# A change to a kernel

A Trainium2 kernel in raw Bass. Each change is traced through the code before it is run; then its result is given, and at the end why.

## The inputs

From the reference program:

~~~python
kernel_name = 'mk_decoder_postln_d1_seqx_r2_44c2c3'
~~~

The reference program's inputs, by name, type and shape:

~~~text
x: float32 [2, 1024, 512]
ctx_1024: float32 [2, 2048, 512]
L0_attn_Wq: float32 [512, 512]
L0_attn_bq: float32 [512]
L0_attn_Wk: float32 [512, 512]
L0_attn_bk: float32 [512]
L0_attn_Wv: float32 [512, 512]
L0_attn_bv: float32 [512]
L0_attn_Wo: float32 [512, 512]
L0_attn_bo: float32 [512]
L0_xattn_wq: float32 [512, 512]
L0_xattn_wk: float32 [512, 512]
L0_xattn_wv: float32 [512, 512]
L0_xattn_wo: float32 [512, 512]
L0_xattn_bo: float32 [512]
L0_ffn_router_w: float32 [512, 8]
L0_ffn_router_b: float32 [8]
L0_ffn_w1: float32 [8, 512, 1024]
L0_ffn_b1: float32 [8, 1024]
L0_ffn_w2: float32 [8, 1024, 512]
L0_ffn_b2: float32 [8, 512]
~~~

## The kernel

This version passes the check below. Parts that the changes do not touch are left out, as marked.

~~~python
import itertools
import numpy as np
from contextlib import ExitStack
import concourse.bass as bass
from concourse import mybir
F32 = mybir.dt.float32
F32R = mybir.dt.float32r
I32 = mybir.dt.int32
U32 = mybir.dt.uint32
ALU = mybir.AluOpType
ACT = mybir.ActivationFunctionType
AX = mybir.AxisListType
P = 128
B, T, M, D = 2, 1024, 2048, 512
H, DH = 16, 32
HG = P // DH
NG = H // HG
# ... lines 18 to 20 left out
MT = M // P
# ... lines 22 to 24 left out
MCH = M // HALF
E, F, TOPK = 8, 1024, 2
NF = F // P
CAP = -(-5 * NTOK * TOPK // (4 * E))
NS = CAP // P
SLOTS = E * CAP
COLS = E * NS
# ... lines 32 to 48 left out
VT = MT // VQ
# ... lines 50 to 54 left out
        self.sem, self.value = sem, 0
class Signal:
    def __init__(self, on, by=1):
        self.on, self.sem, self.by, self.at = on, on.sem, by, {}
# ... lines 59 to 68 left out
    def wait_ge(self, sem, value):
        if self.seen.get(id(sem), 0) < value:
            self.seen[id(sem)] = value
            self.engine.wait_ge(sem, value)
class Steps:
    def __init__(self, engine, sem):
        self.engine, self.sem, self.value = engine, sem, 0
# ... lines 76 to 88 left out
def program(nc, t):
    ctx = ExitStack()
    with ctx:
        def signal(name, by=1):
            return Signal(Semaphore(ctx.enter_context(nc.semaphore(name))), by)
        def signals(name, n, by=1):
            return [signal(f"{name}{i}", by) for i in range(n)]
# ... lines 96 to 102 left out
        v_rows = nc.dram_tensor("v_rows", (B, NG, P, MT, P), F32).ap()
# ... lines 104 to 138 left out
        v_grp = put("v_grp", [P, MT, P])
        probs = [[put(f"probs_{name}{i}", [P, HG, HALF]) for i in range(n)] for name, n in (("sum", 3), ("add", 3))]
# ... lines 141 to 162 left out
        before = put("before", [P, HT + 1, E])
# ... lines 164 to 199 left out
        w_raw = {"v": put("wv_raw", [P, NC, D]), "q": put("wq_raw", [P, NC, D]), "k": raw[1],
                 "ck": k_half, "cv": Shelf(nc, v_half_at)("xwv_raw", [P, NC, D])}
        w_parts["ck"], w_parts["cv"] = w_parts["k"], w_parts["v"]
        put = Shelf(nc, loop_base)
        w1_raw, w1_hi = put("w1_raw", [P, NC, F]), put("w1_hi", [P, NC, F], F32R)
        w2_raw = put("w2_raw", [P, NF, D])
        w2_hi, w2_lo = (put(f"w2_{n}", [P, NF, D], F32R) for n in ("hi", "lo"))
        xe_hi, xe_lo = (put(f"xe_{n}", [P, NC, CAP], F32R) for n in ("hi", "lo"))
        xg = [put(f"xg{i}", [P, D]) for i in range(2)]
        assert put.at <= context_base
        put = Shelf(nc, context_base)
        w1_lo = put("w1_lo", [P, NC, F], F32R)
        hid_hi = put("hid_hi", [P, NF, CAP], F32R)
        xg += [put(f"xg{i}", [P, D]) for i in range(2, NS)]
        b1c = put("b1c", [P, E, NF])
        assert put.at <= tail_base
        put = Shelf(nc, tail_base)
        hid_lo = put("hid_lo", [P, NF, CAP], F32R)
        hid = [put(f"hid{i}", [P, CAP]) for i in range(2)]
        eo = [put(f"eo{i}", [P, D]) for i in range(EO)]
        b2s = [put(f"b2s{i}", [P, D]) for i in range(2)]
        yf = Shelf(nc, loop_base)("y_final", [P, B * NT, D])
        chunks = [t["x_t"][b][:, h * HALF:(h + 1) * HALF] for b in range(B) for h in range(NH)] + \
                 [t["ctx_t"][b][:, c * HALF:(c + 1) * HALF] for b in range(B) for c in range(MCH)]
        groups = [(b, g) for b in range(B) for g in range(NG)]
        turns = [(n, h) for n in range(NG) for h in range(NH)] + \
                [(n, h) for h in range(NH) for n in range(NG, B * NG)]
        turn_of = {key: turn for turn, key in enumerate(turns)}
        stays = [n for i, (n, _) in enumerate(turns) if not i or turns[i - 1][0] != n]
        stay_of = list(itertools.accumulate(int(i > 0 and turns[i - 1][0] != n) for i, (n, _) in enumerate(turns)))
        last_of = {stay: turn for turn, stay in enumerate(stay_of)}
        first_of = {stay: last_of[stay - 1] + 1 if stay else 0 for stay in last_of}
        LAST = len(turns) - 1
        HALF_TURN = MT // 2
        def by_vector(t, s):
            return t == LAST or t == LAST - 1 and s >= HALF_TURN
        def chunk_of(b, mc):
            return B * NH + b * MCH + mc
        const_in = signal("const_in", 13 * 16)
        scratch_init = signal("scratch_init", 2 * 16)
        x_first, wk_first = signals("x_first", NC, 16), signals("wk_first", NC, 16)
        bias_in = signal("bias_in", 5 * 16)
        w_in = {n: signal(f"w{n}_in", 16) for n in ("v", "q", "o", "xq", "ck", "cv")}
        chunk_in = signals("chunk_in", 2, 16)
        ones_out = signal("ones_out", 32)
        x_in, x1_out = signals("x_in", NH, 16), signals("x1_out", NH, 16)
        part_out, v_out = signals("part_out", 2, 32), signals("v_out", 2, 16)
        ones_set = signal("ones_set")
        chunk_hi, weight_hi = signals_on("sources_hi", 2)
        chunk_lo, weight_lo = signals_on("sources_lo", 2)
        x_biased = signal("x_biased", HT)
        keys_summed, values_summed, queries_summed, kv_summed = signals_on("projections_summed", 4)
        keys_biased, keys_below, values_done, keys_done = signals_on("keys_values_done", 4)
        keys_exp, queries_above = signals_on("features_ready", 2)
        queries_below, queries_done = signals_on("queries_done", 2)
        kv_added, kv_masked = signals_on("kv_done", 2)
        heads_summed, heads_scaled = signal("heads_summed"), signal("heads_scaled")
        att_turned, att_t_done = signal("att_turned"), signal("att_t_done")
        projected, row_added = signal("projected"), signal("row_added")
        x1_done, x1_biased = signal("x1_done"), signal("x1_biased", HT)
        x1_turned, x1_t_done = signal("x1_turned"), signal("x1_t_done")
        xq_summed, x1_logits_summed = signals_on("x1_products", 2)
        ctx_k_summed = signal("ctx_k_summed")
        part_hi, part_lo = signal("part_hi"), signal("part_lo")
        ctx_v_summed, ctx_v_copied = signal("ctx_v_summed"), signal("ctx_v_copied")
        k_in = [signals(f"k_in{i}_", MCH, 48) for i in range(2)]
        q_in = signals("q_in", PLACES, 64)
        v_in = signals("v_in", VQ, 16)
        shift_in = signals("shift_in", PLACES, 32)
        ones_in, xwo_in, y_in = signals("ones_in", 2, 64), signal("xwo_in", 5 * 16), signals("y_in", NH, 16)
        parts_in = signal("parts_in", 16)
        max_scored, max_taken = signal("max_scored"), signal("max_taken")
        top_taken, inverted = signals_on("tops_inverses", 2)
        top_hi, shift_copied = signals_on("shift_parts", 2)
        shift_turned = signal("shift_turned")
        scored, exp_done = signal("scored"), signal("exp_done")
        num_summed, num_copied = signal("num_summed"), signal("num_copied")
        pair_added, divided, top_lo = signals_on("pool_done", 3)
        last_pair_added = signal("last_pair_added")
        den_summed, den_copied = signal("den_summed"), signal("den_copied")
        counts_zero, folded = signals_on("fold_done", 2)
        folds_summed, folds_turned = signals_on("folds_summed", 2)
        fold_copied, parts_copied = signals_on("parts_copied", 2)
        xo_summed, xo_added = signal("xo_summed"), signal("xo_added")
        shift_ready, x2_done = signal("shift_ready"), signal("x2_done")
        router_exp = signal("router_exp")
        parts_summed, logits_summed, ranks_summed, table_summed = signals_on("router_summed", 4)
        logits_done, logits_shifted, chosen_ready, before_ready, ranks_taken, hot_ready, table_added = \
            signals_on("routing_done", 7)
        x2_out = signals("x2_out", NH, 32)
        w1_in, w2_in, b2_in = signal("w1_in", 16), signal("w2_in", 16), signals("b2_in", 2, 16)
        b1_in = signal("b1_in", 16)
        tok_ready = signal("tok_ready")
        xg_in = signals("xg_in", NS, 16)
        xe_turned, xe_split_hi, xe_split = signal("xe_turned"), signal("xe_split_hi"), signal("xe_split")
        w1_split_hi, w2_split_hi = signals_on("experts_hi", 2)
        w1_split, w2_split = signals_on("experts_split", 2)
        up_summed, hid_done = signal("up_summed"), signal("hid_done")
        hid_split_hi, hid_split = signal("hid_split_hi"), signal("hid_split")
        down_summed, eo_biased, eo_ready = signal("down_summed"), signal("eo_biased"), signal("eo_ready")
        y_added = signal("y_added", 16)
        yf_in = signals("yf_in", 4, 16)
        final_shift, final_done = signal("final_shift"), signal("final_done")
        out_done = signals("out_done", 2, 16)
        pe_step, dve_step = (ctx.enter_context(nc.semaphore(n)) for n in ("pe_step", "dve_step"))
        signals_of = {
            "load_consts": lambda: (const_in, scratch_init),
            "load_bias": lambda: (bias_in,),
            "load_first": lambda c: (x_first[c], wk_first[c]),
            "load_weight": lambda n: (w_in[n],),
            "load_chunk": lambda m: (chunk_in[m % 2],),
            "fill_ones": lambda: (ones_set,),
            "store_ones": lambda: (ones_out,),
            "split_chunk": lambda m, c: (chunk_hi, chunk_lo),
            "split_weight": lambda n, c: (weight_hi, weight_lo),
            "fetch_x": lambda b, h: (x_in[h], x_biased),
            "keys": lambda m, n: (keys_summed, keys_biased, keys_below, keys_exp),
            "values": lambda m, n: (values_summed, values_done, keys_done),
            "queries": lambda m, g: (queries_summed, queries_below, queries_above, queries_done),
            "kv": lambda m, g: (kv_summed, kv_added),
            "mask_kv": lambda b: (kv_masked,),
            "heads": lambda b, n, p: (heads_summed, heads_scaled),
            "turn_heads": lambda b, n: (att_turned, att_t_done),
            "project": lambda b, n: (projected, row_added),
            "norm1": lambda b, h: (x1_done,),
            "store_x1": lambda b, h: (x1_biased, x1_out[h]),
            "turn_x1": lambda b, h, k: (x1_turned, x1_t_done),
            "x1_logits": lambda b, h: (x1_logits_summed, part_hi, part_out[part_slot["x1_logits", b, h]]),
            "xq": lambda b, h, g: (xq_summed, part_hi, part_lo, part_out[part_slot["xq", b, h, g]]),
            "ctx_k": lambda b, mc, u: (ctx_k_summed, part_hi, part_lo, part_out[part_slot["ctx_k", b, mc, u]]),
            "ctx_v": lambda b, mc, u: (ctx_v_summed, ctx_v_copied, v_out[u % 2]),
            "load_k": lambda stay, c: (k_in[stay % 2][c],),
            "load_q": lambda t: (q_in[t % PLACES],),
            "load_v": lambda stay, c: (v_in[c],),
            "one_rows": lambda i: (ones_in[i],),
            "load_xwo": lambda: (xwo_in,),
            "zero_counts": lambda: (counts_zero,),
            "fold": lambda: (folds_summed, fold_copied),
            "fold_turn": lambda: (folds_turned, folded),
            "max": lambda t, mc, k, j: (max_scored, max_taken),
            "shift_high": lambda t: (top_taken, top_hi),
            "shift_low": lambda t: (top_lo,),
            "shift": lambda t: (shift_turned, shift_copied),
            "load_shift": lambda t: (shift_in[t % PLACES],),
            "score": lambda t, s, j: (scored, exp_done),
            "num": lambda t, s: (num_summed,),
            "copy_num": lambda t: (num_copied,),
            "add_pair": lambda t, s: (last_pair_added if by_vector(t, s) else pair_added,),
            "den": lambda t, s: (den_summed,),
            "copy_den": lambda t: (den_copied,),
            "invert": lambda t, q: (inverted,),
            "divide": lambda t, k: (divided,),
            "fetch_rows": lambda b, h: (y_in[h],),
            "rows": lambda b, h, k, part: (xo_summed, xo_added),
            "row_shift": lambda b, h: (shift_ready,),
            "x2": lambda b, h, k: (x2_done,),
            "store_x2": lambda b, h: (x2_out[h],),
            "fetch_parts": lambda b, h: (parts_in,),
            "parts": lambda b, h: (parts_summed, parts_copied),
            "logits": lambda b, h: (logits_summed, logits_done),
            "route_top": lambda b, h: (logits_shifted, router_exp),
            "route_counts": lambda b, h: (chosen_ready, before_ready),
            "ranks": lambda b, h: (ranks_summed, ranks_taken),
            "hot": lambda b, h, k: (hot_ready,),
            "table": lambda b, h: (table_summed, table_added),
            "fetch_w1": lambda e: (w1_in,),
            "fetch_w2": lambda e: (w2_in,),
            "fetch_b1": lambda: (b1_in,),
            "fetch_b2": lambda e: (b2_in[e % 2],),
            "tokens": lambda: (tok_ready,),
            "gather": lambda e, i: (xg_in[i],),
            "turn_xe": lambda e, i: (xe_turned, xe_split_hi, xe_split),
            "split_w1": lambda e, c: (w1_split_hi, w1_split),
            "split_w2": lambda e, f: (w2_split_hi, w2_split),
            "up": lambda e, f: (up_summed, hid_done, hid_split_hi, hid_split),
            "down": lambda e, i: (down_summed, eo_biased, eo_ready, y_added),
            "fetch_y": lambda q: (yf_in[q],),
            "final": lambda q: (final_shift, final_done, out_done[q % 2]),
        }
        emptied_by = {
            "keys": keys_biased, "values": values_done, "queries": queries_above, "kv": kv_added,
            "heads": heads_scaled, "turn_heads": att_t_done, "project": row_added, "turn_x1": x1_t_done,
            "xq": part_lo, "ctx_k": part_lo, "ctx_v": ctx_v_copied, "max": max_taken, "shift": shift_copied,
            "score": exp_done, "num": num_copied, "den": den_copied, "rows": xo_added, "fold": fold_copied,
# ... lines 384 to 406 left out
        class Ring:
            def __init__(self, *banks):
                self.banks, self.turn = banks, 0
            def next(self):
                self.turn += 1
                return self.banks[(self.turn - 1) % len(self.banks)]
# ... lines 413 to 652 left out
        def denominators(until):
            while pending and pending[0][0] <= until:
# ... lines 655 to 658 left out
                if s == MT - 1:
# ... lines 660 to 694 left out
        context_end = [x.now() for x in (*part_out, *v_out, ctx_k_summed, ctx_v_summed, part_hi, part_lo, ctx_v_copied,
                                         max_taken, shift_copied)]
        def loads_after_scores(t, s):
# ... lines 698 to 700 left out
            if s == MT - 1:
# ... lines 702 to 731 left out
        for turn, (n, h) in enumerate(turns):
            b, g = groups[n]
            stay = stay_of[turn]
            for s in range(0, MT, 2):
                following = (turn, s + 2) if s + 2 < MT else (turn + 1, 0)
                end = turn == LAST and s == MT - 2
                if (turn, s) == (LAST - 1, HALF_TURN):
# ... lines 739 to 750 left out
                if not busy or turn >= LAST - 2:
                    side(WITH_PE)
                due_shifts(clock)
                if following[0] < len(turns):
                    loads_after_scores(following[0], following[1] + 1)
                if s == 0:
                    take_bank(("num", turn), NUM)
                if turn == LAST and s == 0:
                    do("fetch_w1", 0)
                if turn == LAST and s in (4, 6):
                    do("split_w1", 0, s // 2 - 2)
                if end:
                    pending.append((clock, turn, s + 1))
                    denominators(clock)
                do("num", turn, s)
                do("num", turn, s + 1)
                if s == MT - 2:
                    do("copy_num", turn)
                if turn == last_of[stay] and (s + 2) % VT == 0:
                    load_v(stay + 1, s // VT)
                denominators(clock)
                postponed(clock)
                if not end:
                    do("add_pair", turn, s + 1)
                    pending.append((clock + 1, turn, s + 1))
                invert(4 if turn == LAST else (0, 2, 2)[s // 2] if s < 6 else 1, 1)
                if g == NG - 2 and s == 2:
                    start_side(fetch_rows(b, h))
                if (turn, s) == (1, 0):
                    start_side(fold_weights())
                clock += 1
        assert not (sides or pending)
        b, h = B - 1, NH - 1
        for k in range(HT):
            take_bank(("rows", b, h, k, LATE), next_s_bank.next())
            do("rows_first", b, h, k)
        begin_parts(b, h)
        loop_end = (scored, num_summed, den_summed, exp_done, num_copied, den_copied, pair_added, last_pair_added,
                    max_taken, shift_copied, max_scored)
        gates["experts"] = [x.now() for x in loop_end]
        while divisions:
            invert(SHARE, 0)
            postponed(clock)
        postponed(clock + 1)
        plan.append(("gate_sp", "experts"))
        do("fetch_w2", 0)
        do("fetch_b1")
        for k in range(HT):
            do("rows", b, h, k, LATE)
        do("parts", b, h)
        do("row_root", b, h)
        do("row_shift", b, h)
        for k in range(HT):
            do("x2", b, h, k)
        do("store_x2", b, h)
        do("logits", b, h, ring=next_s_bank)
        do("route_top", b, h)
        do("route_counts", b, h)
        do("route_weights", b, h)
        do("ranks", b, h, ring=next_s_bank)
        do("route_slots", b, h)
        for k in range(TOPK):
            do("hot", b, h, k)
        plan.append(("gate_experts", "experts"))
        do("split_w1", 0, 2)
        do("table", b, h, ring=next_s_bank)
        gates["tail"] = [x.now() for x in (divided, xo_summed, xo_added, x2_done, parts_copied, logits_done, logits_summed,
                                           router_exp, ranks_taken, table_added, table_summed, *x2_out)]
        do("tokens")
        do("split_w1", 0, 3)
        up_ring, xe_ring, down_ring = Ring(0, 2), Ring(4, 5), Ring(6, 7)
        def gather(e, i):
            if e < E:
                do("gather", e, i)
        def turn_xe(e, i):
            if e < E:
# ... lines 827 to 830 left out
        for i in range(NS):
            gather(0, i)
        for i in range(NS):
# ... lines 834 to 837 left out
        for e in range(E):
# ... lines 839 to 844 left out
            for i in range(NS):
# ... lines 846 to 855 left out
        down_order = [u[1:] for u in plan if u[0] == "down"]
# ... lines 857 to 884 left out
        def probs_of(t, s):
            tiles = probs[s % 2]
            return tiles[(t * MT + s) // 2 % len(tiles)]
        def probs_before(t, s):
            earlier_step = t * MT + s - 2 * len(probs[s % 2])
            return divmod(earlier_step, MT) if earlier_step >= 0 else None
        block = ctx.enter_context(nc.Block())
        @block.tensor
        def _(_eng):
# ... lines 894 to 1007 left out
            def max_scores(t, mc, k, j):
# ... lines 1009 to 1014 left out
                nc.tensor.matmul(out, queries_of(t)[:, j, tile_of(k)],
                                 keys_of(t)[0:STK + SHIFT, j, mc * HALF:(mc + 1) * HALF], start=True, stop=True) \
                    .then_inc(max_scored.sem, 1)
            def shift(t):
                out = free_bank("shift", t)
                pe.wait_ge(*top_hi[t])
                pe.wait_ge(*top_lo[t])
                nc.tensor.matmul(out[0:SHIFT * HG * HT, 0:P], max_parts[:, t % 2].rearrange("p l j q -> p (l j q)"),
                                 identity[:, :], start=True, stop=True).then_inc(shift_turned.sem, 1)
            def score(t, s, j):
                stay = stay_of[t]
                out = free_bank("score", t, s, j)
                if j == 0:
                    pe.wait_ge(*k_in[stay % 2][s // HT][stay, s // HT])
                    pe.wait_ge(*q_in[t % PLACES][t])
                    pe.wait_ge(*shift_in[t % PLACES][t])
                    pe.wait_ge(*ones_in[stay % 2][stay % 2])
                nc.tensor.matmul(out, keys_of(t)[0:STK + SHIFT, j, tile_of(s)], queries_of(t)[:, j, :],
                                 start=True, stop=True).then_inc(scored.sem, 1)
            def numerators(t, s):
                stay = stay_of[t]
                pe.wait_ge(*exp_done[t, s, HG - 1])
                if t == first_of[stay] and s % VT == 0:
                    pe.wait_ge(*v_in[s // VT][stay, s // VT])
                if s == 0:
                    free_bank("num", t)
                for j in range(HG):
                    done = nc.tensor.matmul(bank(NUM)[j * DH:(j + 1) * DH, :],
                                            v_grp[:, s, j * DH:(j + 1) * DH], probs_of(t, s)[:, j, :],
                                            start=s == 0, stop=s == MT - 1)
                done.then_inc(num_summed.sem, 1)
            def denominators_of(t, s):
                if s == 1:
                    free_bank("den", t)
                tiles = [probs_of(t, s - 1)]
                if t == LAST and s == MT - 1:
                    tiles.append(probs_of(t, s))
                    pe.wait_ge(*exp_done[t, s, HG - 1])
                elif by_vector(t, s):
                    pe.wait_ge(*last_pair_added[t, s])
                else:
                    pe.wait_ge(*pair_added[t, s])
                for tile in tiles:
                    for j in range(HG):
                        done = nc.tensor.matmul(bank(DEN)[j * DH:(j + 1) * DH, :], ones[:, 0:DH], tile[:, j, :],
                                                start=s == 1, stop=s == MT - 1 and tile is tiles[-1])
                done.then_inc(den_summed.sem, 1)
            def rows_first(b, h, k):
                out = free_bank("rows", b, h, k, LATE)
                pe.wait_ge(*xo_added[b, h, k, EARLY])
                accumulate(out, [(identity[:, :], y_nat[h][:, k, :])], stop=False)
            def rows(b, h, k, part):
                unit = ("rows", b, h, k, part)
                out = bank(bank_of[unit]) if part == LATE else free_bank(*unit)
                gs = {EARLY: range(NG - 1), LATE: (NG - 1,), WHOLE: range(NG)}[part]
                for g in gs:
                    pe.wait_ge(*divided[turn_of[b * NG + g, h], k])
                pe.wait_ge(*xwo_in[()])
                accumulate(out, [(heads_t[:, g, tile_of(h * HT + k)], xwo[:, g, :]) for g in gs], start=part != LATE) \
                    .then_inc(xo_summed.sem, 1)
            def parts_first(b, h):
                out = free_bank("parts", b, h)
                pe.wait_ge(*parts_in[b, h])
                accumulate(out, [(identity[:, :], log_parts[:, :])], stop=False)
            def parts(b, h):
                for g in range(NG):
                    pe.wait_ge(*divided[turn_of[b * NG + g, h], HT - 1])
                pe.wait_ge(*folded[()])
                by_column_groups(bank(bank_of["parts", b, h]),
                                 [(head_w[:, g, :], heads_t[:, g, h * HALF:(h + 1) * HALF]) for g in range(NG)],
                                 start=False).then_inc(parts_summed.sem, 1)
            def logits(b, h):
                out = free_bank("logits", b, h)
                pe.wait_ge(*parts_copied[b, h])
                for k in range(HT):
                    done = accumulate(out[:, k * E:(k + 1) * E], [(log_parts[:, tile_of(k)], selector[:, :])])
                done.then_inc(logits_summed.sem, 1)
            def ranks(b, h):
                out = free_bank("ranks", b, h)
# ... lines 1094 to 1110 left out
            def up(e, f):
                first = bank_of["up", e, f] // 2
                free_bank("up", e, f)
                if f == 0:
                    pe.wait_ge(*w1_split[e, NC - 1])
                    pe.wait_ge(*xe_split[e, NS - 1])
# ... lines 1117 to 1145 left out
        def _(_eng):
# ... lines 1147 to 1165 left out
            def keys(m, n):
# ... lines 1167 to 1169 left out
                V.tensor_tensor(pre[s][:, :], bank(bank_of["keys", m, n]), bias_rows["k"][:, :], ALU.add) \
# ... lines 1171 to 1173 left out
            def values(m, n):
# ... lines 1175 to 1178 left out
                V.tensor_tensor(v_half[:, n, :, 0:P], bank(bank_of["values", m, n]).rearrange("p (g e) -> p g e", g=NG),
                                bias_rows["v"][:, :].rearrange("p (g e) -> p g e", g=NG), ALU.add) \
                    .then_inc(values_done.sem, 1)
                dve.wait_ge(*keys_exp[m, n])
                V.scalar_tensor_tensor(k_half[:, n, :], pre[s][:, :], 0.0, low[s][:, :], ALU.max, ALU.add) \
                    .then_inc(keys_done.sem, 1)
            def queries(m, g):
# ... lines 1186 to 1188 left out
                V.tensor_scalar(low[s][:, :], bank(bank_of["queries", m, g]), bq_col[:, g:g + 1], 0.0,
                                ALU.add, ALU.min).then_inc(queries_below.sem, 1)
# ... lines 1191 to 1194 left out
                V.tensor_tensor(q_t[:, g, h * HALF:(h + 1) * HALF], pre[s][:, :], low[s][:, :], ALU.add) \
                    .then_inc(queries_done.sem, 1)
            def kv_sums(m, g):
# ... lines 1198 to 1201 left out
                else:
                    V.tensor_tensor(kv_part[:, g, :], got, kv_part[:, g, :], ALU.add).then_inc(kv_added.sem, 1)
# ... lines 1204 to 1231 left out
            def project(b, n):
# ... lines 1233 to 1235 left out
                V.tensor_tensor(row, bank(bank_of["project", b, n]), row, ALU.add).then_inc(row_added.sem, 1)
                dve.wait_ge(*row_added[b, n])
                tile_statistics(row, n % HT)
            def root_step(a, b, y):
                step.settle(V.tensor_tensor(b, y, y, ALU.mult))
                step.settle(V.tensor_tensor(b, b, a, ALU.mult))
                step.settle(V.scalar_tensor_tensor(y, b, 1.5, y, ALU.add, ALU.mult))
            def root_begun(n, first=0):
                cols = slice(first, first + n)
                var, a, b, y = mean_var[:, cols, 1], rs_a[:, cols], rs_b[:, cols], rs_y[:, cols]
                step.settle(V.tensor_scalar(a, var, EPS, None, ALU.add))
                step.settle(V.tensor_scalar(y.bitcast(I32), a.bitcast(I32), 1, None, ALU.logical_shift_right))
                step.settle(V.tensor_scalar(y.bitcast(I32), y.bitcast(I32), -1.0, float(RSQRT_MAGIC),
                                            ALU.mult, ALU.add))
# ... lines 1250 to 1270 left out
            def take_max(t, mc, k, j):
                dve.wait_ge(*max_scored[t, mc, k, j])
                V.reduce_max(max4[:, tiles_of(t), :, :][:, k, j, mc:mc + 1], bank(bank_of["max", t, mc, k, j]), AX.X) \
                    .then_inc(max_taken.sem, 1)
            def shift_high(t):
                if t >= 2:
                    dve.wait_ge(*top_lo[t - 2])
                dve.wait_ge(*max_taken[t, MCH - 1, HT - 1, HG - 1])
                V.tensor_reduce(top[:, tiles_of(t), :], max4[:, tiles_of(t), :, :], AX.X, ALU.max) \
                    .then_inc(top_taken.sem, 1)
            def add_pair(t, s):
                if by_vector(t, s):
# ... lines 1283 to 1285 left out
                    V.tensor_tensor(a[:, :, :], a[:, :, :], b[:, :, :], ALU.add).then_inc(last_pair_added.sem, 1)
# ... lines 1287 to 1306 left out
            def rows(b, h, k, part):
# ... lines 1308 to 1321 left out
                V.tensor_tensor(row, bank(bank_of["rows", b, h, k, part]), row, ALU.add).then_inc(xo_added.sem, 1)
# ... lines 1323 to 1335 left out
            def logits(b, h):
# ... lines 1337 to 1344 left out
                step.settle(V.tensor_tensor(lg[:, :, :], lg[:, :, :],
                                            router_bias[:, :].unsqueeze(1).to_broadcast([P, HT, E]), ALU.add))
# ... lines 1347 to 1356 left out
            def route_counts(b, h):
# ... lines 1358 to 1361 left out
                V.tensor_tensor(ms[:, :, :], chosen[:, 0], chosen[:, 1], ALU.add).then_inc(chosen_ready.sem, 1)
                dve.wait_ge(*chosen_ready[b, h])
                for k in range(HT - 1):
                    done = V.tensor_tensor(before[:, k + 1, :], before[:, k, :], ms[:, k, :], ALU.add)
# ... lines 1366 to 1369 left out
                step.settle(V.tensor_tensor(before[:, HT, :], before[:, HT - 1, :], ms[:, HT - 1, :], ALU.add))
            def route_weights(b, h):
# ... lines 1372 to 1377 left out
                step.settle(V.tensor_tensor(col["s"][:, :], weight[:, 0, :], weight[:, 1, :], ALU.add))
# ... lines 1379 to 1382 left out
            def ranks(b, h):
# ... lines 1384 to 1386 left out
                V.tensor_tensor(sv[:, :, :], rank, expert_base[:, :].unsqueeze(1).to_broadcast([P, HT, E]), ALU.add) \
                    .then_inc(ranks_taken.sem, 1)
            def route_slots(b, h):
# ... lines 1390 to 1394 left out
                step.settle(V.tensor_scalar(slot[:, :, :], slot[:, :, :], float(FAR), None, ALU.add))
# ... lines 1396 to 1410 left out
            def table_sums(b, h):
                dve.wait_ge(*table_summed[b, h])
                V.tensor_tensor(table[:, :, :], bank(bank_of["table", b, h])[:, 0:2 * COLS]
                                .rearrange("p (w c) -> p w c", w=2), table[:, :, :], ALU.add) \
                    .then_inc(table_added.sem, 1)
            def tokens():
                dve.wait_ge(*table_added[B - 1, NH - 1])
                step.settle(V.tensor_scalar(tok_f[:, :], table[:, 0, :], 0.0, empty_row[:, :], ALU.is_equal, ALU.mult))
                step.settle(V.tensor_tensor(tok_f[:, :], tok_f[:, :], table[:, 0, :], ALU.add))
                step.settle(V.tensor_scalar(tok_f[:, :], tok_f[:, :], float(NTOK), None, ALU.add))
# ... lines 1421 to 1438 left out
            def down(e, i):
                out = eo[(e * NS + i) % EO]
                turn = e * NS + i
                dve.wait_ge(*down_summed[e, i])
                dve.wait_ge(*b2_in[e % 2][e])
                if turn >= EO:
                    dve.wait_ge(*y_added[down_order[turn - EO]])
                V.tensor_tensor(out[:, :], bank(bank_of["down", e, i]), b2s[e % 2][:, :], ALU.add) \
                    .then_inc(eo_biased.sem, 1)
                dve.wait_ge(*eo_biased[e, i])
                V.tensor_scalar(out[:, :], out[:, :], table[:, 1, turn:turn + 1], None, ALU.mult) \
# ... lines 1450 to 1466 left out
            here = {"gate_loop": pass_gate, "gate_second": pass_gate, "gate_experts": pass_gate, "gate_tail": pass_gate,
# ... lines 1468 to 1471 left out
                    "add_pair": add_pair, "invert": invert, "zero_counts": zero_counts, "rows": rows,
# ... lines 1473 to 1481 left out
        def _(_eng):
# ... lines 1483 to 1533 left out
                    act.wait_ge(*part_out[s][part_before[unit]])
                S.activation(out_parts[s][0][:, :].bitcast(F32), bank(bank_of[unit]), ACT.Identity,
                             bias=first_lane[:, 0:1]).then_inc(part_hi.sem, 1)
            def ctx_k(b, mc, u):
                split_part(ctx_k_summed[b, mc, u], ("ctx_k", b, mc, u))
            def ctx_v(b, mc, u):
                s = u % 2
                act.wait_ge(*ctx_v_summed[b, mc, u])
                act.wait_ge(*queries_done[B * NH - 1, NG - 1])
                if b or mc or u >= 2:
                    turn = (b * MCH + mc) * NG + u - 2
                    act.wait_ge(*v_out[s][turn // (MCH * NG), turn // NG % MCH, turn % NG])
                S.activation(pre[s][:, :], bank(bank_of["ctx_v", b, mc, u]), ACT.Copy).then_inc(ctx_v_copied.sem, 1)
            def shift_high(t):
                act.wait_ge(*top_taken[t])
                if t >= 2:
                    act.wait_ge(*shift_turned[t - 2])
                S.activation(max_parts[:, t % 2, 0].bitcast(F32R), top[:, tiles_of(t), :].rearrange("p q j -> p j q"),
                             ACT.Copy) \
                    .then_inc(top_hi.sem, 1)
            def shift(t):
                act.wait_ge(*shift_turned[t])
                if t:
                    act.wait_ge(*shift_in[(t - 1) % PLACES][t - 1])
                S.activation(shift_rows[:, :], bank(bank_of["shift", t])[0:SHIFT * HG * HT, 0:P], ACT.Copy, scale=-1.0) \
                    .then_inc(shift_copied.sem, 1)
            def score(t, s, j):
                act.wait_ge(*scored[t, s, j])
                if j == 0 and probs_before(t, s):
                    t0, s0 = probs_before(t, s)
                    act.wait_ge(*num_summed[t0, s0])
                    if s0 % 2 == 0:
                        act.wait_ge(*den_summed[t0, s0 + 1])
                    elif by_vector(t0, s0):
                        act.wait_ge(*last_pair_added[t0, s0])
                    else:
                        act.wait_ge(*pair_added[t0, s0])
                S.activation(probs_of(t, s)[:, j, :], bank(bank_of["score", t, s, j]), ACT.Exp, scale=SCALE) \
                    .then_inc(exp_done.sem, 1)
            def copy_num(t):
                act.wait_ge(*num_summed[t, MT - 1])
                if t:
                    act.wait_ge(*divided[t - 1, HT - 1])
                S.activation(num_c[:, :], bank(NUM), ACT.Copy).then_inc(num_copied.sem, 1)
            def copy_den(t):
                act.wait_ge(*den_summed[t, MT - 1])
                if t:
                    act.wait_ge(*divided[t - 1, HT - 1])
                S.activation(den_c[:, :], bank(DEN), ACT.Copy).then_inc(den_copied.sem, 1)
            def x2(b, h, k):
                row = y_nat[h][:, k, :]
                act.wait_ge(*shift_ready[b, h])
                late = ("rows", b, h, k, LATE)
                S.activation(row, bank(bank_of[late]) if late in bank_of else row, ACT.Identity, bias=neg_shift[:, k:k + 1], scale=rs_y[:, k:k + 1]) \
                    .then_inc(x2_done.sem, 1)
            def fold():
                act.wait_ge(*folds_summed[()])
                S.activation(log_parts[:, :], bank(bank_of["fold",]), ACT.Copy).then_inc(fold_copied.sem, 1)
            def parts(b, h):
                act.wait_ge(*parts_summed[b, h])
                S.activation(log_parts[:, :], bank(bank_of["parts", b, h]), ACT.Copy).then_inc(parts_copied.sem, 1)
            def route_top(b, h):
                act.wait_ge(*logits_shifted[b, h])
                S.activation(ex8[:, :, :], sv[:, :, :], ACT.Exp).then_inc(router_exp.sem, 1)
            def turn_xe(e, i):
                act.wait_ge(*xe_turned[e, i])
                if e:
                    act.wait_ge(*up_summed[e - 1, NF - 1])
                S.activation(xe_hi[:, :, tile_of(i)],
                             bank(bank_of["turn_xe", e, i]).rearrange("p (c n) -> p c n", c=NC), ACT.Copy) \
                    .then_inc(xe_split_hi.sem, 1)
            def split_w1(e, c):
                act.wait_ge(*w1_in[e])
                if e:
                    act.wait_ge(*up_summed[e - 1, NF - 1])
                S.activation(w1_hi[:, c, :], w1_raw[:, c, :], ACT.Copy).then_inc(w1_split_hi.sem, 1)
            def split_w2(e, f):
                act.wait_ge(*w2_in[e])
                if e:
                    act.wait_ge(*down_summed[e - 1, NS - 1])
                S.activation(w2_hi[:, f:f + 2, :], w2_raw[:, f:f + 2, :], ACT.Copy).then_inc(w2_split_hi.sem, 1)
            def up(e, f):
# ... lines 1616 to 1623 left out
                if e:
                    act.wait_ge(*down_summed[e - 1, NS - 1])
# ... lines 1626 to 1643 left out
                    "x1_logits": x1_logits, "fold": fold, "parts": parts, "route_top": route_top, "turn_xe": turn_xe,
                    "split_w1": split_w1,
                    "split_w2": split_w2, "up": up, "final": final}
            for stage, *key in plan:
                if stage in here:
                    here[stage](*key)
            for x in out_done:
                act.wait_ge(*x.now())
        @block.gpsimd
        def _(_eng):
            pool, G = Waits(nc.gpsimd), nc.gpsimd
            def load_consts():
                for tile, src in ((identity, t["identity"]), (same_head, t["same_head"]), (head_of, t["head_of"]),
                                  (earlier, t["earlier"]), (ones, t["ones"]), (expert_no, t["expert_no"]),
                                  (expert_base, t["expert_base"]), (token_no, t["token_no"]),
                                  (selector, t["selector"]), (first_lane, t["first_lane"]),
                                  (empty_row, t["empty_row"])):
                    G.dma_start(tile[:, :], src).then_inc(const_in.sem, 16)
                G.dma_start(router_bias[:, :], t["L0_ffn_router_b"].partition_broadcast(P)).then_inc(const_in.sem, 16)
                G.dma_start(router_pad[:, :, :], t["router_pad"].rearrange("(c p) e -> p c e", p=P)) \
                    .then_inc(const_in.sem, 16)
                G.dma_start(x2_rows[NTOK:, :], t["zeros"]).then_inc(scratch_init.sem, 16)
                G.dma_start(y_rows[NTOK:, :], t["zeros"]).then_inc(scratch_init.sem, 16)
            def pass_gate(name):
                for at in gates[name]:
                    pool.wait_ge(*at)
            def fetch_x(b, h):
                pool.wait_ge(*x_in[h][b, h])
                pool.wait_ge(*bias_in[()])
                for k in range(HT):
                    G.tensor_tensor(x_nat[h][:, k, :], x_nat[h][:, k, :], bias_rows["o"][:, :], ALU.add) \
                        .then_inc(x_biased.sem, 1)
            def add_pair(t, s):
                if not by_vector(t, s):
                    a, b = probs_of(t, s - 1), probs_of(t, s)
                    pool.wait_ge(*exp_done[t, s, HG - 1])
                    pool.wait_ge(*num_summed[t, s - 1])
                    for j in range(HG):
                        done = G.tensor_tensor(a[:, j, :], a[:, j, :], b[:, j, :], ALU.add)
                    done.then_inc(pair_added.sem, 1)
            def store_x1(b, h):
                pool.wait_ge(*x1_turned[b, h, HT - 1])
                for k in range(HT):
                    G.tensor_tensor(x_nat[h][:, k, :], x_nat[h][:, k, :], bias_rows["xo"][:, :], ALU.add) \
                        .then_inc(x1_biased.sem, 1)
            def shift_low(t):
                pool.wait_ge(*top_hi[t])
                G.tensor_tensor(max_parts[:, t % 2, 1], top[:, tiles_of(t), :].rearrange("p q j -> p j q"),
                                max_parts[:, t % 2, 0], ALU.subtract) \
                    .then_inc(top_lo.sem, 1)
            def divide(t, k):
                n, h = turns[t]
                b, g = groups[n]
                pool.wait_ge(*num_copied[t])
                pool.wait_ge(*inverted[t, (k + 1) * SHARE - 1])
                if k == 0 and b:
                    pool.wait_ge(*xo_summed[b - 1, h, HT - 1, WHOLE])
                G.tensor_tensor(heads_t[:, g, h * HALF + k * P:h * HALF + (k + 1) * P],
                                num_c[:, tile_of(k)], den_c[:, tile_of(k)], ALU.mult).then_inc(divided.sem, 1)
            def gather(e, i):
                pool.wait_ge(*scratch_init[()])
                pool.wait_ge(*tok_ready[()])
                for x in x2_out:
                    pool.wait_ge(*x.now())
                if e:
                    pool.wait_ge(*xe_turned[e - 1, i])
                turn = e * NS + i
                G.indirect_dma_start(out=xg[i][:, :], out_offset=None, in_=x2_rows,
                                     in_offset=bass.IndirectOffsetOnAxis(ap=tok[:, turn:turn + 1], axis=0)) \
                    .then_inc(xg_in[i].sem, 16)
            def down(e, i):
                turn = e * NS + i
                pool.wait_ge(*eo_ready[e, i])
                if turn:
                    pool.wait_ge(*y_added[down_order[turn - 1]])
                G.indirect_dma_start(out=y_rows, in_=eo[turn % EO][:, :], in_offset=None, compute_op=ALU.add,
                                     out_offset=bass.IndirectOffsetOnAxis(ap=tok[:, turn:turn + 1], axis=0)) \
                    .then_inc(y_added.sem, 16)
            here = {"gate_loop": pass_gate, "gate_second": pass_gate, "gate_experts": pass_gate, "gate_tail": pass_gate,
                    "load_consts": load_consts, "fetch_x": fetch_x, "shift_low": shift_low, "add_pair": add_pair,
                    "store_x1": store_x1, "divide": divide,
                    "gather": gather, "down": down}
            for stage, *key in plan:
                if stage in here:
                    here[stage](*key)
        @block.sync
        def _(_eng):
            sp, Q = Waits(nc.sync), nc.sync
            def pass_gate(name):
                for at in gates[name]:
                    sp.wait_ge(*at)
            def load_first(c):
                rows_of_chunk = tile_of(c)
                Q.dma_start(raw[0][:, c, :], chunks[0][rows_of_chunk, :]).then_inc(x_first[c].sem, 16)
                Q.dma_start(w_raw["k"][:, c, :], t["wk_t"][rows_of_chunk, :]).then_inc(wk_first[c].sem, 16)
            def load_bias():
                for n in ("k", "v", "o"):
                    Q.dma_start(bias_rows[n][:, :], t[f"L0_attn_b{n}"].partition_broadcast(P)).then_inc(bias_in.sem, 16)
                Q.dma_start(bias_rows["xo"][:, :], t["L0_xattn_bo"].partition_broadcast(P)).then_inc(bias_in.sem, 16)
                Q.dma_start(bq_col[:, :], t["bq_cols"]).then_inc(bias_in.sem, 16)
            def load_weight(name):
                src, tile = {"v": ("wv_t", w_raw["v"]), "q": ("wq_t", w_raw["q"]), "o": ("wo_t", wo),
                             "xq": ("xwq_t", wxq), "ck": ("xwk_t", w_raw["ck"]), "cv": ("xwv_t", w_raw["cv"])}[name]
                if name in ("ck", "cv"):
                    sp.wait_ge(*kv_summed[B * NH - 1, NG - 1])
                Q.dma_start(tile[:, :, :], t[src].rearrange("(c p) n -> p c n", p=P)).then_inc(w_in[name].sem, 16)
            def load_chunk(m):
                if m == 1:
                    sp.wait_ge(*weight_lo["k", NC - 1])
                else:
                    sp.wait_ge(*chunk_lo[m - 2, NC - 1])
                Q.dma_start(raw[m % 2][:, :, :], chunks[m].rearrange("(c p) n -> p c n", p=P)) \
# ... lines 1756 to 1804 left out
            def load_q(t):
# ... lines 1806 to 1810 left out
                if t >= PLACES:
                    sp.wait_ge(*scored[t - PLACES, MT - 1, HG - 1])
# ... lines 1813 to 1825 left out
            def load_shift(t):
                sp.wait_ge(*shift_copied[t])
                sp.wait_ge(*max_taken[t, MCH - 1, HT - 1, HG - 1])
# ... lines 1829 to 1858 left out
            def fetch_w1(e):
                if e:
                    sp.wait_ge(*w1_split[e - 1, NC - 1])
                else:
                    sp.wait_ge(*scored[LAST - 1, MT - 1, HG - 1])
                if e == 1:
                    sp.wait_ge(*xe_turned[0, NS - 1])
# ... lines 1866 to 1872 left out
            def fetch_b2(e):
                if e >= 2:
                    sp.wait_ge(*eo_biased[e - 2, NS - 1])
                Q.dma_start(b2s[e % 2][:, :], t["L0_ffn_b2"][e].partition_broadcast(P)).then_inc(b2_in[e % 2].sem, 16)
            def fetch_y(q):
                Q4 = B * NT // 4
                sp.wait_ge(*y_added.now())
# ... lines 1880 to 1934 left out
~~~

## The check

Each version is built for the chip and then run in the instruction-level simulator with its race detector on. The run must end, and the outputs must be finite and agree with the reference within bounds. A version can fail by a data race, a semaphore race, a deadlock, NaN or inf, wrong values, a read of memory that it has not written, or a refusal by the build. The simulator fills memory that was never written with NaN and refuses most reads of bytes that still belong to an earlier tile.

## Change 1, to the kernel above

~~~diff
--- before.py
+++ after.py
@@ -1714,8 +1714,8 @@
             def down(e, i):
                 turn = e * NS + i
                 pool.wait_ge(*eo_ready[e, i])
-                if turn:
-                    pool.wait_ge(*y_added[down_order[turn - 1]])
+                if e:
+                    pool.wait_ge(*y_added[down_order[e * NS - 1]])
                 G.indirect_dma_start(out=y_rows, in_=eo[turn % EO][:, :], in_offset=None, compute_op=ALU.add,
                                      out_offset=bass.IndirectOffsetOnAxis(ap=tok[:, turn:turn + 1], axis=0)) \
                     .then_inc(y_added.sem, 16)
~~~

### Trace

1. The only hunk is in gpsimd `down(e, i)`. Before, every scatter with `turn` > 0 waited on `y_added[down_order[turn - 1]]`, the scatter just before it. After, only e > 0 waits, on `y_added[down_order[e * NS - 1]]`. Touched: DRAM `y_rows`, the `eo` ring, the index columns `tok[:, turn]`, and the semaphore `y_added` (by 16).

2. Sizes. `chunks` uses `x_t[b]` in halves; T = 1024 and B = 2, so NTOK is 2048. CAP = ceil(5·2048·2/(4·8)) = 640, NS = CAP/P = 5, so E·NS = 40 scatters, 128 rows each. `down_order[e * NS - 1]` for e = 1 is entry 4, the last scatter of expert 0 if the plan runs expert by expert.

3. Waits by hand. Turn 0: `eo_ready[0,0]` only. Turn 1 (e = 0, i = 1): `eo_ready[0,1]` only, where it formerly waited for `y_added` >= 16. Turns 2, 3, 4: the same. Turn 5 (e = 1): `y_added` >= 80. Turns 6 to 9: again 80, already seen by `Waits`, so nothing is emitted. Turn 39 (e = 7): 35·16 = 560, passed already by turn 35. Within an expert, up to five scatters may be in flight.

4. Do two scatters of one expert touch the same bytes of `y_rows`? For real tokens, top-2 picks two distinct experts, so a token holds one slot in one expert. Slots of one expert hold distinct tokens, hence distinct rows. Across experts a row may repeat, and the wait at 80·e covers that.

5. What of empty slots? `tokens()` computes `(table == 0) * empty_row`, adds the table, then adds NTOK. A filled slot stores a token offset below zero; an empty one gives NTOK + `empty_row[p]`. `empty_row` is loaded as a constant and used as `empty_row[:, :]`, a per-partition scalar, so the same partition gives the same row in every column. `y_rows[NTOK:, :]` is zeroed as a dump area. Two tiles of one expert that both have empty slots at partition p would thus accumulate into the same row NTOK + `empty_row[p]`.

6. Do two tiles of an expert have empty slots together? Capacity is 1.25 times the mean load of 512. An expert with 512 or fewer tokens leaves tile 4 (slots 512 to 639) empty and part of tile 3 too when it has fewer than 512. Eight loads sum to at most 4096, so their mean is at most 512; unless all equal 512, some expert has fewer and leaves slots empty in tile 3 and in tile 4. Slot placement could be p-major, but then either way a deficit over 128 must put two empties on one partition under a 5-tile split, or on neighbouring tiles of it. With count n < 512, over 128 empty slots share 128 partitions, so some partition has two by pigeonhole, in different columns. The dump row is shared by two scatters.

7. Is anything else ordering those two? Both are indirect DMAs with `compute_op=ALU.add` from the Pool queue. The Trainium skill's DMA page says that nothing holds the bytes between an accumulate's read and its write, even on the same ring, and asks for a wait on the earlier DMA's semaphore. Issue order is not completion order. `eo_ready[0,4]` comes from VectorE after the PE; the visible `down` there waits on `y_added[down_order[turn - EO]]` when `turn >= EO`. EO's definition is not printed. If EO were 1 that would serialise them, but `eo` is a ring and the Pool wait on turn - 1 would have been pointless; with EO >= 2, turn and turn - 1 stay unordered.

8. Do the values matter? Empty slots have weight `table[:, 1]` of zero, so they add zeros to dump rows that are not tokens. No wrong number follows. A race detector that compares accesses by the `y_rows` operand sees two read-modify-writes without an edge, whether it reasons by actual rows (the dump rows) or by the whole tensor.

9. Semaphore side. With several increments of 16 in flight on `y_added`, the VectorE wait `y_added[down_order[turn - EO]]` asks for a middle value, for example 16, while later scatters of the same expert may also be adding. Sixteen engine increments from scatters 0 and 1 can mix and satisfy 16 before scatter 0 has landed; `eo` reuse could then overwrite a source still being read. That is a semaphore race, reachable at turn EO when EO < NS. For EO >= NS the waited value can still be mid-expert, but at turn EO it may already have been passed.

10. Deadlock: the removed waits only relax order and e·80 is reached by earlier scatters. Shapes, space and operands are unchanged.

11. Ranking. The overlap on `y_rows` appears at scatter 1, or at expert 0's tiles with empties, with no edge. The mixed count on `y_added` is the second fault and depends on EO. The forecast is a data race on the DRAM accumulate, with the semaphore race as the close rival.

Verdict before the run: it fails with a data race (chance of passing: 13 in 100).

### Result

The version failed with a semaphore race.

~~~text
SemaphoreRace: DVE (I-15165) waits for semaphore $225 y_added >= 16, which can be met by Pool (I-20523) (incremented it to 16) and also by Pool (I-20539) (incremented it to 48): on hardware the wait may pass after either.
~~~

## Trying a fix

Step 9 found this. The wait for `y_added` >= 16 belongs to VectorE `down` at turn EO; 48 is scatter 2's count, unordered against it. Each tile needs its own semaphore. Steps 5 and 6 also require order between the tiles likely to hold empty slots, 3 and 4.

~~~diff
--- before.py
+++ after.py
@@ -298,5 +298,5 @@
         hid_split_hi, hid_split = signal("hid_split_hi"), signal("hid_split")
         down_summed, eo_biased, eo_ready = signal("down_summed"), signal("eo_biased"), signal("eo_ready")
-        y_added = signal("y_added", 16)
+        y_added = signals("y_added", NS, 16)
         yf_in = signals("yf_in", 4, 16)
         final_shift, final_done = signal("final_shift"), signal("final_done")
@@ -373,5 +373,5 @@
             "split_w2": lambda e, f: (w2_split_hi, w2_split),
             "up": lambda e, f: (up_summed, hid_done, hid_split_hi, hid_split),
-            "down": lambda e, i: (down_summed, eo_biased, eo_ready, y_added),
+            "down": lambda e, i: (down_summed, eo_biased, eo_ready, y_added[i]),
             "fetch_y": lambda q: (yf_in[q],),
             "final": lambda q: (final_shift, final_done, out_done[q % 2]),
@@ -1443,5 +1443,6 @@
                 dve.wait_ge(*b2_in[e % 2][e])
                 if turn >= EO:
-                    dve.wait_ge(*y_added[down_order[turn - EO]])
+                    e0, i0 = down_order[turn - EO]
+                    dve.wait_ge(*y_added[i0][e0, i0])
                 V.tensor_tensor(out[:, :], bank(bank_of["down", e, i]), b2s[e % 2][:, :], ALU.add) \
                     .then_inc(eo_biased.sem, 1)
@@ -1715,9 +1716,13 @@
                 turn = e * NS + i
                 pool.wait_ge(*eo_ready[e, i])
-                if e:
-                    pool.wait_ge(*y_added[down_order[e * NS - 1]])
+                if e and i == 0:
+                    for k in range(NS):
+                        pool.wait_ge(*y_added[k][e - 1, k])
+                if i >= NS - 2:
+                    for k in range(i):
+                        pool.wait_ge(*y_added[k][e, k])
                 G.indirect_dma_start(out=y_rows, in_=eo[turn % EO][:, :], in_offset=None, compute_op=ALU.add,
                                      out_offset=bass.IndirectOffsetOnAxis(ap=tok[:, turn:turn + 1], axis=0)) \
-                    .then_inc(y_added.sem, 16)
+                    .then_inc(y_added[i].sem, 16)
             here = {"gate_loop": pass_gate, "gate_second": pass_gate, "gate_experts": pass_gate, "gate_tail": pass_gate,
                     "load_consts": load_consts, "fetch_x": fetch_x, "shift_low": shift_low, "add_pair": add_pair,
@@ -1877,5 +1882,6 @@
             def fetch_y(q):
                 Q4 = B * NT // 4
-                sp.wait_ge(*y_added.now())
+                for x in y_added:
+                    sp.wait_ge(*x.now())
                 Q.dma_start(yf[:, q * Q4:(q + 1) * Q4, :],
                             y_rows[q * Q4 * P:(q + 1) * Q4 * P, :].rearrange("(n p) d -> p n d", p=P)) \
~~~

Each semaphore now carries one scatter at a time, because the next expert starts only after all five counts. Tiles 0 to 2 may still overlap; tiles 3 and 4 wait. Four more semaphores should fit. The remaining risks are a detector that takes all of `y_rows` as written, an expert with fewer than 256 tokens, whose tiles 1 and 2 would share dump rows, and a left-out use of `y_added`. Chance of passing: 57 in 100.

The patched version passed the check.

The run confirms that one semaphore per tile, with the waits that go with it, cures the semaphore race; the patched version was not run on a chip. "Each tile needs its own semaphore" is too strong: restoring the order would also do. Up to three scatters still overlap; tiles 3 and 4 give that up. The semaphore race does not need those waits: they are there for the dump rows. That choice guesses at left-out slot placement, and no run tested it alone. The wait at `i == 0` also takes it that the plan runs `down` expert by expert from tile 0; those lines are left out. `fetch_y` was adapted too.

## Why change 1 failed

The rule follows from the DMA page of the Trainium skill: for DMAs in flight on one semaphore, a wait for a middle value that its engine does not already know to be met is sound only if every increment that it does not count is ordered after the wait or after the increments that it counts. Before the change, each scatter started only after the full count of the one before it, which gave every value of `y_added` a single meaning.

A chip would be exposed too. Each SWDGE DMA posts sixteen separate +1 writes, and a mixture could release VectorE to overwrite an `eo` tile still being read.

The trace in hindsight. Step 11 went wrong: it ranked "The overlap on `y_rows`" first and put the semaphore fault second as one that "depends on EO". Step 9 had already found the right wait and the right mixing of counts, then limited it to "EO < NS". That limit is too tight: with `EO` equal to `NS` the wait at turn `EO` still asks for 16, and VectorE has no other printed wait on a `y_added` value before it. Here the race needs only a later scatter that need follow neither this wait nor the full count of scatter 0, as with the third scatter for `EO` from 3 to `NS`.

The `y_rows` overlap of steps 5 to 8 rests on the dump rows, and no run settles it. The failing run did not report it, and the patched version passed with tiles 0 to 2 free to overlap but with tiles 3 and 4 ordered. That speaks against a check that takes the whole of `y_rows` as written by each scatter, and says nothing of tiles that do share dump rows. For an expert with few tokens the overlap could remain among the free tiles; by step 8 it would add only zeros.

To carry over. When a change lets several DMAs that increment one semaphore be in flight together, list every engine's wait on that semaphore; a wait that its engine does not already know to be met is a semaphore race if some increment that it does not count is ordered neither after the wait nor after the increments that it counts, even if the DMAs' own data never overlap.
